# Feed-forward stage: new order of the convolution taps, halo copies, GELU and look-ahead maxima on ScalarE and VectorE

A Trainium2 kernel in raw Bass, reviewed for correctness before it was run.

## The reference

~~~python
import numpy as np
import jax
import jax.numpy as jnp
def _softmax(x, axis=-1):
    return jax.nn.softmax(x, axis=axis)
def _gelu(x):
    return jax.nn.gelu(x, approximate=True)
def _silu(x):
    return jax.nn.silu(x)
def _sigmoid(x):
    return jax.nn.sigmoid(x)
def _layernorm(x, axis=-1, eps=1e-5):
    m = jnp.mean(x, axis=axis, keepdims=True)
    v = jnp.var(x, axis=axis, keepdims=True)
    return (x - m) / jnp.sqrt(v + eps)
def _scatter_add(tgt, idx, src, axis=0):
    return tgt.at[idx].add(src)
def _segment_sum(src, seg, n):
    return jax.ops.segment_sum(src, seg, n)
kernel_name = 'mk_conv_seq_d2_conv_nhwc192_eb567d'
def setup_inputs(seed: int = 0):
    np.random.seed(seed)
    _w = jnp.asarray
    def _rec_inputs():
        import jax
        import jax.numpy as jnp
        _gk = jax.random.key(seed)
        x = -0.0001538 + 1 * jax.random.normal(jax.random.fold_in(_gk, 1), (8, 64, 64, 192), jnp.float32)
        return x
    x = _rec_inputs()
    def _L0_conv_setup():
        import jax, jax.numpy as jnp
        import numpy as np
        C = 192
        RATIO = 8
        DQK = C // RATIO
        DV = C // RATIO
        B, H, W = (8, 64, 64)
        key = jax.random.key(seed)
        ks = jax.random.split(key, 5)
        tensor = jax.random.normal(ks[0], (B, H, W, C), dtype=jnp.float32)
        w_q = jax.random.normal(ks[1], (C, DQK), dtype=jnp.float32) * (1.0 / np.sqrt(C))
        w_k = jax.random.normal(ks[2], (C, DQK), dtype=jnp.float32) * (1.0 / np.sqrt(C))
        w_v = jax.random.normal(ks[3], (C, DV), dtype=jnp.float32) * (1.0 / np.sqrt(C))
        w_o = jax.random.normal(ks[4], (DV, C), dtype=jnp.float32) * (1.0 / np.sqrt(DV))
        gamma = jnp.float32(0.1)
        return {'tensor': tensor, 'w_q': w_q, 'w_k': w_k, 'w_v': w_v, 'w_o': w_o, 'gamma': gamma}
    _L0_conv_all = _L0_conv_setup()
    _L0_conv_in = {k: v for k, v in _L0_conv_all.items() if k in ('w_q', 'w_k', 'w_v', 'w_o', 'gamma', )}
    del _L0_conv_all
    def _L1_conv_setup():
        import jax, jax.numpy as jnp
        import numpy as np
        from jax import lax
        B, H, W, C = (32, 64, 64, 192)
        DIN = 2 * C
        EPS = 1e-05
        def _scan_dir(x, d):
            b, h, w, c = x.shape
            if d == 0:
                return x.reshape(b, h * w, c)
            if d in (1, 2):
                return x.transpose(0, 2, 1, 3).reshape(b, w * h, c)
            return jnp.flip(x, axis=2).transpose(0, 2, 1, 3).reshape(b, w * h, c)
        def _seq_block(s, fc1_w, fc1_b, conv_w, conv_b, fc2_w, fc2_b):
            h = jnp.einsum('blc,dc->bld', s, fc1_w) + fc1_b
            hc = h.transpose(0, 2, 1)
            hc = lax.conv_general_dilated(hc, conv_w, window_strides=(1,), padding=[(1, 1)], dimension_numbers=('NCH', 'OIH', 'NCH'), feature_group_count=conv_w.shape[0])
            hc = hc + conv_b[None, :, None]
            h = jax.nn.gelu(hc.transpose(0, 2, 1), approximate=False)
            return jnp.einsum('bld,cd->blc', h, fc2_w) + fc2_b
        key = jax.random.key(seed)
        ks = jax.random.split(key, 12)
        s = 0.02
        return {'x': jax.random.normal(ks[0], (B, H, W, C), dtype=jnp.float32), 'norm_w': jnp.ones((C,), jnp.float32), 'norm_b': jnp.zeros((C,), jnp.float32), 'sel_w1': jax.random.normal(ks[1], (16, 4), jnp.float32) * 0.5, 'sel_b1': jnp.zeros((16,), jnp.float32), 'sel_w2': jax.random.normal(ks[2], (4, 16), jnp.float32) * 0.5, 'sel_b2': jnp.zeros((4,), jnp.float32), 'fc1_w': jax.random.normal(ks[3], (DIN, C), jnp.float32) * s, 'fc1_b': jnp.zeros((DIN,), jnp.float32), 'conv_w': jax.random.normal(ks[4], (DIN, 1, 3), jnp.float32) * 0.3, 'conv_b': jnp.zeros((DIN,), jnp.float32), 'fc2_w': jax.random.normal(ks[5], (C, DIN), jnp.float32) * s, 'fc2_b': jnp.zeros((C,), jnp.float32)}
    _L1_conv_all = _L1_conv_setup()
    _L1_conv_in = {k: v for k, v in _L1_conv_all.items() if k in ('norm_w', 'norm_b', 'sel_w1', 'sel_b1', 'sel_w2', 'sel_b2', 'fc1_w', 'fc1_b', 'conv_w', 'conv_b', 'fc2_w', 'fc2_b', )}
    del _L1_conv_all
    return {
        "x": x,
        "L0_conv_w_q": _L0_conv_in["w_q"],
        "L0_conv_w_k": _L0_conv_in["w_k"],
        "L0_conv_w_v": _L0_conv_in["w_v"],
        "L0_conv_w_o": _L0_conv_in["w_o"],
        "L0_conv_gamma": _L0_conv_in["gamma"],
        "L1_conv_norm_w": _L1_conv_in["norm_w"],
        "L1_conv_norm_b": _L1_conv_in["norm_b"],
        "L1_conv_sel_w1": _L1_conv_in["sel_w1"],
        "L1_conv_sel_b1": _L1_conv_in["sel_b1"],
        "L1_conv_sel_w2": _L1_conv_in["sel_w2"],
        "L1_conv_sel_b2": _L1_conv_in["sel_b2"],
        "L1_conv_fc1_w": _L1_conv_in["fc1_w"],
        "L1_conv_fc1_b": _L1_conv_in["fc1_b"],
        "L1_conv_conv_w": _L1_conv_in["conv_w"],
        "L1_conv_conv_b": _L1_conv_in["conv_b"],
        "L1_conv_fc2_w": _L1_conv_in["fc2_w"],
        "L1_conv_fc2_b": _L1_conv_in["fc2_b"],
    }
def reference(x, L0_conv_w_q, L0_conv_w_k, L0_conv_w_v, L0_conv_w_o, L0_conv_gamma, L1_conv_norm_w, L1_conv_norm_b, L1_conv_sel_w1, L1_conv_sel_b1, L1_conv_sel_w2, L1_conv_sel_b2, L1_conv_fc1_w, L1_conv_fc1_b, L1_conv_conv_w, L1_conv_conv_b, L1_conv_fc2_w, L1_conv_fc2_b):
    import jax
    import jax.numpy as jnp
    def _L0_conv_ref(tensor, w_q, w_k, w_v, w_o, gamma):
        import jax, jax.numpy as jnp
        import numpy as np
        C = 192
        RATIO = 8
        DQK = C // RATIO
        DV = C // RATIO
        B, H, W = (8, 64, 64)
        b, h, w, c = tensor.shape
        L = h * w
        q = jnp.einsum('bhwc,cd->bhwd', tensor, w_q).reshape(b, L, DQK)
        k = jnp.einsum('bhwc,cd->bhwd', tensor, w_k).reshape(b, L, DQK)
        v = jnp.einsum('bhwc,cd->bhwd', tensor, w_v).reshape(b, L, DV)
        scores = jnp.einsum('bqd,bkd->bqk', q, k)
        beta = jax.nn.softmax(scores, axis=-1)
        attn = jnp.einsum('bqk,bkd->bqd', beta, v).reshape(b, h, w, DV)
        out = gamma * jnp.einsum('bhwd,dc->bhwc', attn, w_o)
        return out + tensor
    def _L1_conv_ref(x, norm_w, norm_b, sel_w1, sel_b1, sel_w2, sel_b2, fc1_w, fc1_b, conv_w, conv_b, fc2_w, fc2_b):
        import jax, jax.numpy as jnp
        import numpy as np
        from jax import lax
        B, H, W, C = (32, 64, 64, 192)
        DIN = 2 * C
        EPS = 1e-05
        def _scan_dir(x, d):
            b, h, w, c = x.shape
            if d == 0:
                return x.reshape(b, h * w, c)
            if d in (1, 2):
                return x.transpose(0, 2, 1, 3).reshape(b, w * h, c)
            return jnp.flip(x, axis=2).transpose(0, 2, 1, 3).reshape(b, w * h, c)
        def _seq_block(s, fc1_w, fc1_b, conv_w, conv_b, fc2_w, fc2_b):
            h = jnp.einsum('blc,dc->bld', s, fc1_w) + fc1_b
            hc = h.transpose(0, 2, 1)
            hc = lax.conv_general_dilated(hc, conv_w, window_strides=(1,), padding=[(1, 1)], dimension_numbers=('NCH', 'OIH', 'NCH'), feature_group_count=conv_w.shape[0])
            hc = hc + conv_b[None, :, None]
            h = jax.nn.gelu(hc.transpose(0, 2, 1), approximate=False)
            return jnp.einsum('bld,cd->blc', h, fc2_w) + fc2_b
        b, h, w, c = x.shape
        mu = x.mean(-1, keepdims=True)
        var = ((x - mu) ** 2).mean(-1, keepdims=True)
        xn = (x - mu) / jnp.sqrt(var + EPS) * norm_w + norm_b
        g = xn.mean(-1)[:, None]
        gp = jnp.pad(g, ((0, 0), (0, 0), (1, 1), (1, 1)), mode='reflect')
        grad_h = jnp.abs(gp[:, :, :, 2:] - gp[:, :, :, :-2])
        grad_v = jnp.abs(gp[:, :, 2:, :] - gp[:, :, :-2, :])
        sh = grad_h.mean(axis=(2, 3))
        sv = grad_v.mean(axis=(2, 3))
        scores = jnp.concatenate([sh, sv, (sh + sv) / 2, jnp.abs(sh - sv)], axis=1)
        hid = jax.nn.relu(scores @ sel_w1.T + sel_b1)
        logits = hid @ sel_w2.T + sel_b2
        dir_idx = jnp.argmax(logits, axis=-1)
        outs = []
        for d in range(4):
            seq = _scan_dir(xn, d)
            proc = _seq_block(seq, fc1_w, fc1_b, conv_w, conv_b, fc2_w, fc2_b)
            outs.append(proc.reshape(b, h, w, c))
        stacked = jnp.stack(outs)
        sel = stacked[dir_idx, jnp.arange(b)]
        return x + sel
    def _gn(v, G=32, eps=1e-5):
        B_, H_, W_, C_ = v.shape
        g = v.reshape(B_, H_, W_, G, C_ // G)
        m = jnp.mean(g, axis=(1, 2, 4), keepdims=True)
        s = jnp.var(g, axis=(1, 2, 4), keepdims=True)
        return ((g - m) / jnp.sqrt(s + eps)).reshape(v.shape)
    def _ln_c(v, eps=1e-6):
        m = jnp.mean(v, axis=-1, keepdims=True)
        s = jnp.var(v, axis=-1, keepdims=True)
        return (v - m) / jnp.sqrt(s + eps)
    def _ln_t(v, eps=1e-5):
        m = jnp.mean(v, axis=-1, keepdims=True)
        s = jnp.var(v, axis=-1, keepdims=True)
        return (v - m) / jnp.sqrt(s + eps)
    def _to_tokens(v):
        B_, H_, W_, C_ = v.shape
        return v.reshape(B_, H_ * W_, C_)
    def _from_tokens(t, like):
        return t.reshape(like.shape)
    x = _L0_conv_ref(x, L0_conv_w_q, L0_conv_w_k, L0_conv_w_v, L0_conv_w_o, L0_conv_gamma)
    x = _L1_conv_ref(x, L1_conv_norm_w, L1_conv_norm_b, L1_conv_sel_w1, L1_conv_sel_b1, L1_conv_sel_w2, L1_conv_sel_b2, L1_conv_fc1_w, L1_conv_fc1_b, L1_conv_conv_w, L1_conv_conv_b, L1_conv_fc2_w, L1_conv_fc2_b)
    return x
_drawn_inputs = setup_inputs
def setup_inputs(seed=0):
    import zlib
    import numpy as np
    out = dict(_drawn_inputs(seed))
    spreads = {'L1_conv_norm_w': (1.0, 0.6),
     'L1_conv_norm_b': (0.0, 0.8),
     'L1_conv_sel_b1': (0.0, 0.1),
     'L1_conv_sel_b2': (0.0, 0.1),
     'L1_conv_fc1_b': (0.0, 0.697),
     'L1_conv_conv_b': (0.0, 0.421),
     'L1_conv_fc2_b': (0.0, 0.1)}
    factors = {}
    for name, (base, spread) in spreads.items():
        noise = np.random.default_rng([zlib.crc32(name.encode()), seed]).standard_normal(out[name].shape)
        drawn = base * np.exp(spread * noise) if base else spread * noise
        out[name] = jnp.asarray(drawn.astype(out[name].dtype))
    for name, factor in factors.items():
        out[name] = (out[name] * factor).astype(out[name].dtype)
    return out
~~~

## The kernel before

This version passed the check below.

Parts that the change does not touch are left out, as marked.

~~~python
import concourse.bass as bass
from concourse import mybir
from contextlib import ExitStack
F32 = mybir.dt.float32
F32R = mybir.dt.float32r
I32 = mybir.dt.int32
ALU = mybir.AluOpType
ACT = mybir.ActivationFunctionType
AX = mybir.AxisListType
P = 128
B, HH, WW, C = 8, 64, 64, 192
L = HH * WW
HC = C // 2
D = C // 8
DIN = 2 * C
M1 = DIN // P
CH = 512
NCH = L // CH
TC = CH // P
NT = L // P
G = 32
WARM = 4
RW = CH // WW
NQ = NT // WARM
PS_SLOTS = 8
LN_EPS = 1e-5
OW = C + 1
QT = 4
FIRST = TC + 2
AHEAD = FIRST * QT
PAIRS = NT * QT
N_STEPS = 15
N_SETUP = 7 + M1 + 2 + 2 + 1
N_DIR = 17
def conv_seq_two_layers(nc, x, wqkv, wo, gamma, nwb, nwc, nbc, nb0, sw1, sb1, sw2, sb2,
                        fc1, fc1b, cw, cb, fc2, fc2b, consts, out):
    ctx = ExitStack()
    with ctx:
        def sb(name, shape, dt=F32):
            return ctx.enter_context(nc.sbuf_tensor(name, shape, dt))
        def sem(name):
            return ctx.enter_context(nc.semaphore(name))
# ... lines 43 to 46 left out
        WQKV = sb("WQKV", [HC, 2, 3 * G])
        WO = sb("WO", [P, OW])
        gam = sb("gam", [P, 1])
        NWB = sb("NWB", [P, C])
        NWC = sb("NWC", [HC, 2])
        NBC = sb("NBC", [HC, 2])
# ... lines 53 to 55 left out
        CW = sb("CW", [P, M1, 3])
        CB = sb("CB", [P, M1])
# ... lines 58 to 63 left out
        RANK = sb("RANK", [1, 4])
        nbm = sb("nbm", [P, 1])
        XL = sb("XL", [P, 2, TC, C])
        XTC = sb("XTC", [HC, 2, 2, CH])
        QA = sb("QA", [P, L], F32R)
        KA = sb("KA", [P, L], F32R)
        VT = sb("VT", [G, 2, CH])
        V = sb("V", [P, NT, G])
        QC = sb("QC", [P, FIRST * P], F32R)
        MP = sb("MP", [P, FIRST, QT])
        NM = sb("NM", [P, TC])
        PE_ = sb("PE_", [P, PS_SLOTS, CH])
        PVS = sb("PVS", [P, CH])
        XR = sb("XR", [P, TC, C])
        RS = sb("RS", [P, 2])
        X1 = sb("X1", [P, NT, C])
        ST = sb("ST", [P, TC, 6])
        CST = sb("CST", [P, 5, TC])
        TMP = sb("TMP", [P, 6, TC])
        nmr = sb("nmr", [P, TC])
        rstd = sb("rstd", [P, TC])
        XN = sb("XN", [P, TC, C])
        GW = sb("GW", [P, TC, C])
        GS = sb("GS", [P, NT])
        GG = sb("GG", [P, NT])
        DV = sb("DV", [P, NT])
        SA = sb("SA", [P, 2])
        XNT = sb("XNT", [HC, 2, L])
        HB = sb("HB", [P, 2, M1, CH + 2])
        T = sb("T", [P, 2, M1, CH])
        SC = sb("SC", [1, 4])
        HID = sb("HID", [1, 16])
        LG = sb("LG", [1, 4, 16])
        LO = sb("LO", [1, 4])
        MX = sb("MX", [1, 1])
        EQ = sb("EQ", [1, 4])
        DF = sb("DF", [1, 1])
        DI = sb("DI", [1, 1], I32)
        PS = ctx.enter_context(nc.psum_tensor("PS", [P, 8, CH], F32))
# ... lines 103 to 169 left out
        NW = len(loads)
# ... lines 171 to 177 left out
        def _(sp):
# ... lines 179 to 193 left out
            def first_tiles(n):
                sp.wait_ge(parts_copied[0], n * 64 + 64)
                sp.dma_start(QC[:, :].bitcast(F32), QA[:, 0:FIRST * P].bitcast(F32)).then_inc(first_loaded, 16)
            def prepare(n):
                for c in range(2, NCH):
# ... lines 199 to 208 left out
            def first_window(b):
                sp.wait_ge(s1_done, b * PAIRS + AHEAD)
                for t in range(FIRST, FIRST + 4):
                    load_query(t, t % 4)
            def residual(b, j):
                sp.wait_ge(x1_ready, b * (2 * NCH) + j * 2 + 2)
                sp.dma_start(XR[:, :, :], chunk_of(x_t, b, j)).then_inc(xr_loaded, 16)
            def attend(b, j, tiles):
                for k in range(tiles):
                    sp.wait_ge(s1_done, b * PAIRS + j * (4 * QT) + (AHEAD + (k + 1) * QT))
                    load_query(j * 4 + (FIRST + 4 + k), (FIRST + k) % 4)
                    if k == 1:
                        residual(b, j)
# ... lines 222 to 283 left out
                pool.wait_ge(gs_ready, b * NCH + c + 1)
                pool.tensor_tensor(GW[:, :, :], XN[:, :, :], NWB[:, :].unsqueeze(1).broadcast_to([P, TC, C]),
                                   ALU.mult).then_inc(gw_ready, 1)
                xv = X1[:, bass.ds(c * TC, TC), :]
                pool.tensor_tensor(xv, xv, B2[:, :].unsqueeze(1).broadcast_to([P, TC, C]), ALU.add).then_inc(x1b_ready, 1)
            def attention(b):
                with pool.Fori(0, NCH - 1) as c:
                    statistics(b, c)
                    weigh(b, c)
            with pool.Fori(0, B - 1) as b:
                attention(b)
                statistics(b, NCH - 1)
                weigh(b, NCH - 1)
            attention(B - 1)
            statistics(B - 1, NCH - 1)
            weigh(B - 1, NCH - 1)
        @block.scalar
        def _(act):
            act.wait_ge(wload, 16 * NW)
            act.wait_ge(wb1, 1)
            for m in range(M1):
                nc.scalar.activation(FB1[:, m:m + 1], PS[:, 0, m:m + 1], ACT.Identity,
                                     bias=FB1[:, m:m + 1]).then_inc(setup, 1)
            def copy_xt(n, c):
                act.wait_ge(xt_done, n * NCH + (c + 3))
                act.wait_ge(proj_done, n * NCH + (c + 1))
                nc.scalar.activation(XTC[:, c % 2, 0, :], PS[0:HC, 2 * (c % 2), :], ACT.Copy).then_inc(xtc_a, 1)
            def high_parts(n, c):
                act.wait_ge(proj_done, n * NCH + (c + 3))
                cols = slice(c * CH, (c + 1) * CH)
                nc.scalar.activation(VT[:, c % 2, :], PS[2 * G:3 * G, 4 + c % 2, :], ACT.Copy)
                nc.scalar.activation(QA[0:G, cols], PS[0:G, 4 + c % 2, :], ACT.Copy)
                nc.scalar.activation(KA[G:2 * G, cols], PS[G:2 * G, 4 + c % 2, :], ACT.Copy).then_inc(high_done, 1)
            def copy_sums(b, j):
                act.wait_ge(pv_done, b * (NCH * NQ) + j * NQ + (NQ + 2))
                act.wait_ge(o_done, b * (2 * NCH) + j * 2 + 2)
                nc.scalar.activation(PVS[:, :], PS[:, 6, :], ACT.Copy).then_inc(pvs_ready, 1)
            def copy_xnt(b, c, k):
                act.wait_ge(xnt_done, b * (2 * NCH) + c * 2 + (k + 3))
                nc.scalar.activation(XNT[:, k, :].rearrange("p (w h) -> p w h", h=HH)[:, :, bass.ds(c * RW, RW)],
                                     PS[0:HC, 7, :].rearrange("p (h w) -> p w h", w=WW), ACT.Copy).then_inc(xnt_a, 1)
            def normalise(b, j, t):
                if t == 0:
                    act.wait_ge(rstd_ready, b * NCH + j + 2)
                    act.wait_ge(xnt_done, b * (2 * NCH) + j * 2 + 2)
                    act.wait_ge(gw_ready, b * NCH + j + 1)
                nc.scalar.activation(XN[:, t, :], X1[:, bass.ds(j * TC + t, 1), :].rearrange("p a c -> p (a c)"),
                                     ACT.Identity, bias=nmr[:, t:t + 1], scale=rstd[:, t:t + 1]).then_inc(xn_ready, 1)
            def turn(b, n):
                if b is not None:
                    copy_sums(b, NCH - 1)
                if n is not None:
                    copy_xt(n, 0)
                for c in range(NCH):
                    if n is not None:
                        if c < NCH - 1:
                            copy_xt(n, c + 1)
                        high_parts(n, c)
                    if b is not None:
                        if c == 3:
                            for t in range(TC):
                                normalise(b, NCH - 1, t)
                        if c in (4, 5):
                            copy_xnt(b, NCH - 1, c - 4)
            def maximum_row(b, j):
                act.wait_ge(mrow_done, b * NCH + j + 1)
                nc.scalar.activation(QA[0:1, bass.ds(j * CH, CH)], PS[0:1, 7, :], ACT.Copy).then_inc(qm_ready, 1)
            def attend(b, j, with_max, with_out):
                for t in range(NT):
                    if t % WARM == 0:
                        act.wait_ge(pv_done, b * (NCH * NQ) + j * NQ + (t // WARM + 1))
                    act.wait_ge(s2_done, b * (NCH * NT) + j * NT + (t + 1))
                    nc.scalar.activation(PE_[:, t % PS_SLOTS, :], PS[:, score_bank(j, t), :], ACT.Exp).then_inc(exp_done, 1)
                    if with_out:
                        if t == 3:
                            copy_sums(b, j - 1)
                        if t in (19, 21, 23, 25):
                            normalise(b, j - 1, (t - 19) // 2)
                        if t in (27, 31):
                            copy_xnt(b, j - 1, 0 if t == 27 else 1)
                    if with_max and t == 17:
                        maximum_row(b, j + 1)
            def attention(b):
                maximum_row(b, 0)
                attend(b, 0, True, False)
                with act.Fori(1, NCH - 1) as j:
                    attend(b, j, True, True)
                attend(b, NCH - 1, False, True)
            def hidden_chunk(b, c, s):
                act.wait_ge(conv_done, b * NCH + c + 1)
                for m in range(M1):
                    act.wait_ge(fc1_done, b * (NCH * M1) + c * M1 + (m + 1))
                    nc.scalar.activation(HB[:, s, m, 1:CH + 1], PS[:, 3 + m, :], ACT.Identity,
                                         bias=FB1[:, m:m + 1]).then_inc(h_ready, 1)
            def middle_tap(b, c, s):
                act.wait_ge(fc2_done, b * (2 * NCH) + c * 2 + 2)
                act.wait_ge(h_ready, b * (NCH * M1) + c * M1 + 2 * M1)
                for m in range(M1):
                    ins = nc.scalar.activation(T[:, s, m, :], HB[:, s, m, 1:CH + 1], ACT.Identity,
                                               bias=CB[:, m:m + 1], scale=CW[:, m, 1:2])
                ins.then_inc(mid_ready, 1)
            def gelu(b, c, s):
                act.wait_ge(conv_done, b * NCH + c + 3)
                nc.scalar.activation(T[:, s], T[:, s], ACT.Gelu).then_inc(gelu_done, 1)
            def feed_forward(b):
                hidden_chunk(b, 0, 0)
                middle_tap(b, 0, 0)
                hidden_chunk(b, 1, 1)
                with act.Fori(0, NCH // 2 - 1) as i:
                    for u in range(2):
                        gelu(b, i * 2 + u, u)
                        middle_tap(b, i * 2 + (u + 1), 1 - u)
                        hidden_chunk(b, i * 2 + (u + 2), u)
                gelu(b, NCH - 2, 0)
                middle_tap(b, NCH - 1, 1)
                gelu(b, NCH - 1, 1)
            turn(None, 0)
            with act.Fori(0, B - 1) as b:
                attention(b)
                turn(b, b + 1)
                feed_forward(b)
            attention(B - 1)
            turn(B - 1, None)
            feed_forward(B - 1)
        @block.vector
        def _(dve):
            dve.wait_ge(wload, 16 * NW)
            nc.vector.tensor_scalar(WO[:, 0:C], WO[:, 0:C], gam[:, 0:1], None, ALU.mult).then_inc(setup, 1)
            nc.vector.tensor_reduce(nbm[:, :], NB0[:, :], AX.X, ALU.add).then_inc(wprep, 1)
            dve.wait_ge(wprep, 1)
            nc.vector.tensor_scalar(nbm[:, :], nbm[:, :], 1.0 / C, None, ALU.mult).then_inc(setup, 1)
            dve.wait_ge(wb1, 1)
            for k in range(2):
                nc.vector.tensor_scalar(W1[:, k, :], W1[:, k, :], NWC[:, k:k + 1], None, ALU.mult).then_inc(setup, 1)
            dve.sem_inc(setup, 1)
            dve.wait_ge(setup, N_SETUP)
            def copy_xt(n, c):
                dve.wait_ge(xt_done, n * NCH + (c + 3))
                dve.wait_ge(proj_done, n * NCH + (c + 1))
                nc.vector.tensor_copy(XTC[:, c % 2, 1, :], PS[0:HC, 2 * (c % 2) + 1, :]).then_inc(xtc_v, 1)
            def low_parts(n, c):
                cols = slice(c * CH, (c + 1) * CH)
                dve.wait_ge(high_done, n * NCH + (c + 1))
                nc.vector.tensor_tensor(QA[2 * G:3 * G, cols], PS[0:G, 4 + c % 2, :], QA[0:G, cols].bitcast(F32),
                                        ALU.subtract)
                nc.vector.scalar_tensor_tensor(KA[0:G, cols], PS[G:2 * G, 4 + c % 2, :], ident[G:2 * G, G:G + 1],
                                               KA[G:2 * G, cols].bitcast(F32), ALU.add, ALU.subtract).then_inc(low_done, 1)
            def copy_v(n, c):
                dve.wait_ge(vt_done, n * NCH + (c + 1))
                nc.vector.tensor_copy(V[:, c * TC:(c + 1) * TC, 0:D],
                                      PS[:, 6, 0:TC * G].rearrange("p (t e) -> p t e", e=G)[:, :, 0:D]).then_inc(v_ready, 1)
            def take_max(b, unit, tile, quarter, bank):
                dve.wait_ge(s1_done, b * PAIRS + unit + 1)
                if isinstance(quarter, int):
                    where = MP[:, tile, quarter:quarter + 1]
                else:
                    where = MP[:, tile, bass.ds(quarter, 1)]
                nc.vector.tensor_reduce(where, PS[:, bank:bank + 2, :], AX.XY, ALU.max).then_inc(max_done, 1)
            def join_max(b, j, units):
                dve.wait_ge(max_done, b * PAIRS + units + 2)
                nc.vector.tensor_reduce(NM[:, :], MP[:, 0:TC, :], AX.X, ALU.max, negate=True).then_inc(nm_ready, 1)
            def add_layer0(b, j, h):
                n = b * (2 * NCH) + j * 2
                if h == 0:
                    dve.wait_ge(xr_loaded, b * (16 * NCH) + j * 16 + 16)
                    dve.wait_ge(stored, b * (16 * NCH) + 16)
                dve.wait_ge(o_done, n + (h + 3))
                ov = PS[:, 7, 0:2 * OW].rearrange("p (t c) -> p t c", c=OW)
                nc.vector.reciprocal(RS[:, :], ov[:, :, C]).then_inc(rs_ready, 1)
                dve.wait_ge(rs_ready, n + (h + 1))
                for t in range(2):
                    ins = nc.vector.scalar_tensor_tensor(
                        X1[:, bass.ds(j * TC + (2 * h + t), 1), :].rearrange("p a c -> p (a c)"),
                        ov[:, t, 0:C], RS[:, t:t + 1], XR[:, 2 * h + t, :], ALU.mult, ALU.add)
                ins.then_inc(x1_ready, 1)
            def token_statistics(b, j, h):
                if h == 0:
                    dve.wait_ge(rstd_ready, b * NCH + j + 1)
                dve.wait_ge(x1_ready, b * (2 * NCH) + j * 2 + (h + 3))
                carry(dve)
                for t in range(2):
                    ins = nc.vector.bn_stats(ST[:, 2 * h + t, :],
                                             X1[:, bass.ds(j * TC + (2 * h + t), 1), :].rearrange("p a c -> p (a c)"))
                ins.then_inc(bn_done, 1)
            def sum_weighted(b, j):
                dve.wait_ge(gw_ready, b * NCH + j + 2)
                nc.vector.tensor_reduce(GS[:, bass.ds(j * TC, TC)], GW[:, :, :], AX.X, ALU.add).then_inc(gs_ready, 1)
            def attend(b, j, units, with_out):
                for u in range(max(units, 1)):
                    if u < units:
                        take_max(b, j * (4 * QT) + (AHEAD + u), (u // QT + FIRST) % 4, u % QT, 2 * (u % 2))
                    if with_out:
                        if u == 2 or units == 0:
                            add_layer0(b, j - 1, 0)
                        if u == 3 or units == 0:
                            token_statistics(b, j - 1, 0)
                        if u == 4 or units == 0:
                            add_layer0(b, j - 1, 1)
                        if u == 5 or units == 0:
                            token_statistics(b, j - 1, 1)
                    if u == 2 * QT - 1:
                        join_max(b, j + 1, j * (4 * QT) + (AHEAD + 2 * QT))
                        dve.wait_ge(nm_ready, b * NCH + j + 2)
                    if with_out and (u == min(14, units - 1) or units == 0):
                        sum_weighted(b, j - 1)
            def attention(b):
                attend(b, 0, 4 * QT, False)
                with dve.Fori(1, NCH - 2) as j:
                    attend(b, j, 4 * QT, True)
                attend(b, NCH - 2, 2 * QT, True)
                attend(b, NCH - 1, 0, True)
            step = [0]
            def link(b, ins):
                step[0] += 1
                ins.then_inc(dir_step, 1)
                dve.wait_ge(dir_step, b * N_DIR + step[0])
            def gradient_input(b):
                dve.wait_ge(gs_ready, b * NCH + (NCH + 1))
                nc.vector.tensor_scalar(GG[:, :], GS[:, :], 1.0 / C, nbm[:, 0:1], ALU.mult, ALU.add).then_inc(g_ready, 1)
            def gradient_sums(b):
                step[0] = 0
                dve.wait_ge(diff_done, b + 1)
                link(b, nc.vector.tensor_copy(DV[:, :], PS[:, 7, NT:2 * NT]))
                link(b, nc.vector.tensor_tensor(DV[:, 0:NT - 1], PS[:, 7, NT + 1:2 * NT], DV[:, 0:NT - 1], ALU.subtract))
                link(b, nc.vector.tensor_reduce(SA[:, 0:1], PS[:, 7, 0:NT], AX.X, ALU.add, apply_absolute_value=True))
                link(b, nc.vector.tensor_reduce(SA[:, 1:2], DV[:, 0:NT - 1], AX.X, ALU.add, apply_absolute_value=True))
                dve.sem_inc(sa_ready, 1)
            def choose_direction(b):
                dve.wait_ge(mean_done, b + 1)
                link(b, nc.vector.tensor_copy(SC[:, 0:2], PS[0:1, 7, 0:2]))
                link(b, nc.vector.tensor_scalar(SC[:, 2:3], SC[:, 0:1], SC[:, 1:2], 0.5, ALU.add, ALU.mult))
                link(b, nc.vector.tensor_scalar(SC[:, 3:4], SC[:, 0:1], SC[:, 1:2], None, ALU.subtract))
                link(b, nc.vector.scalar_tensor_tensor(SC[:, 3:4], SC[:, 3:4], -1.0, SC[:, 3:4], ALU.mult, ALU.max))
                for k in range(4):
                    link(b, nc.vector.scalar_tensor_tensor(HID[:, :], SW1[:, k, :], SC[:, k:k + 1],
                                                           SB1[:, :] if k == 0 else HID[:, :], ALU.mult, ALU.add))
                for k in range(4):
                    ins = nc.vector.scalar_tensor_tensor(LG[:, k, :], HID[:, :], 0.0, SW2[:, k, :], ALU.max, ALU.mult)
                link(b, ins)
                link(b, nc.vector.tensor_reduce(LO[:, :], LG[:, :, :], AX.X, ALU.add))
                link(b, nc.vector.tensor_tensor(LO[:, :], LO[:, :], SB2[:, :], ALU.add))
                link(b, nc.vector.tensor_reduce(MX[:, :], LO[:, :], AX.X, ALU.max))
                link(b, nc.vector.scalar_tensor_tensor(EQ[:, :], LO[:, :], MX[:, 0:1], RANK[:, :], ALU.is_equal, ALU.mult))
                assert step[0] == N_DIR, step[0]
                nc.vector.tensor_reduce(DF[:, :], EQ[:, :], AX.X, ALU.add).then_inc(dir_ready, 1)
                dve.wait_ge(dir_ready, b * 2 + 1)
                nc.vector.tensor_copy(DI[:, :], DF[:, :]).then_inc(dir_ready, 1)
            def turn(b, n):
                if n is not None:
                    copy_xt(n, 0)
                for c in range(NCH):
                    if n is not None:
                        if c < NCH - 1:
                            copy_xt(n, c + 1)
                        low_parts(n, c)
                        if c >= 1:
                            copy_v(n, c - 1)
                    if b is not None:
                        if c in (0, 1):
                            add_layer0(b, NCH - 1, c)
                            token_statistics(b, NCH - 1, c)
                        if c == 5:
                            sum_weighted(b, NCH - 1)
                            gradient_input(b)
                        if c == 6:
                            gradient_sums(b)
                        if c == 7:
                            choose_direction(b)
                if n is not None:
                    copy_v(n, NCH - 1)
            def halos(b, c, s):
                dve.wait_ge(h_ready, b * (NCH * M1) + c * M1 + 2 * M1)
                nc.vector.tensor_copy(HB[:, 1 - s, :, CH + 1:CH + 2], HB[:, s, :, 1:2])
                nc.vector.tensor_copy(HB[:, s, :, 0:1], HB[:, 1 - s, :, CH:CH + 1]).then_inc(halo, 1)
                dve.wait_ge(halo, b * (NCH + 1) + c + 1)
            def first_tap(b, c, s):
                dve.wait_ge(mid_ready, b * NCH + c + 1)
                for m in range(M1):
                    ins = nc.vector.scalar_tensor_tensor(T[:, s, m, :], HB[:, s, m, 0:CH], CW[:, m, 0:1], T[:, s, m, :],
                                                         ALU.mult, ALU.add)
                ins.then_inc(tap, 1)
            def last_tap(b, c, s):
                dve.wait_ge(tap, b * NCH + c + 1)
                for m in range(M1):
                    ins = nc.vector.scalar_tensor_tensor(T[:, s, m, :], HB[:, s, m, 2:CH + 2], CW[:, m, 2:3], T[:, s, m, :],
                                                         ALU.mult, ALU.add)
                ins.then_inc(conv_done, 1)
            def add_layer1(b, c):
                dve.wait_ge(x1b_ready, b * NCH + c + 1)
                for h in range(2):
                    dve.wait_ge(fc2_done, b * (2 * NCH) + c * 2 + (h + 5))
                    xv = X1[:, bass.ds(c * TC + 2 * h, 2), :]
                    ins = nc.vector.tensor_tensor(xv, PS[:, 6 + h, 0:2 * C].rearrange("p (t c) -> p t c", c=C), xv, ALU.add)
                ins.then_inc(out_ready, 1)
            def ahead(n, quarter, tiles):
                if n is not None:
                    for k in tiles:
                        take_max(n, quarter * FIRST + k, k, quarter, ahead_bank(quarter, k))
            def end_ahead(n):
                if n is not None:
                    join_max(n, 0, AHEAD)
                    dve.wait_ge(nm_ready, n * NCH + 1)
                    nc.vector.tensor_copy(MP[:, 0:FIRST - TC, :], MP[:, TC:FIRST, :]).then_inc(early_moved, 1)
                    dve.wait_ge(early_moved, n + 1)
            def feed_forward(b, n):
                nc.vector.memset(HB[:, 0, :, 0:1], 0.0).then_inc(halo, 1)
                ahead(n, 0, range(FIRST))
                halos(b, 1, 1)
                first_tap(b, 0, 0)
                last_tap(b, 0, 0)
                with dve.Fori(0, NCH // 2 - 1) as i:
                    for u in range(2):
                        ahead(n, i + 1, (3 * u,))
                        halos(b, i * 2 + (u + 2), u)
                        first_tap(b, i * 2 + (u + 1), 1 - u)
                        ahead(n, i + 1, (3 * u + 1,))
                        last_tap(b, i * 2 + (u + 1), 1 - u)
                        ahead(n, i + 1, (3 * u + 2,))
                        add_layer1(b, i * 2 + u)
                end_ahead(n)
                nc.vector.memset(HB[:, 1, :, CH + 1:CH + 2], 0.0).then_inc(halo, 1)
                dve.wait_ge(halo, b * (NCH + 1) + NCH + 1)
                first_tap(b, NCH - 1, 1)
                last_tap(b, NCH - 1, 1)
                add_layer1(b, NCH - 2)
                add_layer1(b, NCH - 1)
            turn(None, 0)
            for q in range(QT):
                ahead(0, q, range(FIRST))
            end_ahead(0)
            with dve.Fori(0, B - 1) as b:
                attention(b)
                turn(b, b + 1)
                feed_forward(b, b + 1)
            attention(B - 1)
            turn(B - 1, None)
            feed_forward(B - 1, None)
        @block.tensor
        def _(pe):
            pe.wait_ge(wload, 16 * NW)
            for m in range(M1):
                for k in range(2):
                    ins = nc.tensor.matmul(PS[:, 0, m:m + 1], W1[:, k, m * P:(m + 1) * P], NBC[:, k:k + 1],
                                           start=(k == 0), stop=(k == 1))
            ins.then_inc(wb1, 1)
            pe.wait_ge(setup, N_SETUP)
            for s, count in ((xt_done, 2), (xtc_a, 2), (xtc_v, 2), (proj_done, 2), (low_done, 2), (v_ready, 1),
                             (max_done, 2), (exp_done, 2), (pv_done, 2), (pvs_ready, 1), (o_done, 2), (x1_ready, 2),
                             (rstd_ready, 1), (xn_ready, 1), (gw_ready, 1), (gs_ready, 1), (xnt_done, 2), (h_ready, M1),
                             (conv_done, 2), (fc2_done, 4), (out_ready, 1), (stored, 16)):
                pe.sem_inc(s, count)
            def transpose_x(n, c):
                u = c % 2
                pe.wait_ge(xl_loaded[u], n * (8 * NCH) + (c // 2 + 1) * 16)
                pe.wait_ge(xtc_a, n * NCH + (c + 1))
                pe.wait_ge(xtc_v, n * NCH + (c + 1))
                for t in range(TC):
                    for k in range(2):
                        ins = nc.tensor.transpose(PS[0:HC, 2 * u + k, t * P:(t + 1) * P],
                                                  XL[:, u, t, k * HC:(k + 1) * HC], ident[:, :])
                ins.then_inc(xt_done, 1)
            def project(n, c):
                u = c % 2
                pe.wait_ge(low_done, n * NCH + (c + 1))
                pe.wait_ge(xtc_a, n * NCH + (c + 3))
                pe.wait_ge(xtc_v, n * NCH + (c + 3))
                for k in range(2):
                    ins = nc.tensor.matmul(PS[0:3 * G, 4 + u, :], WQKV[:, k, :], XTC[:, u, k, :],
                                           start=(k == 0), stop=(k == 1))
                ins.then_inc(proj_done, 1)
            def v_by_key(n, c):
                pe.wait_ge(high_done, n * NCH + (c + 1))
                pe.wait_ge(v_ready, n * NCH + (c + 1))
                for t in range(TC):
                    ins = nc.tensor.matmul(PS[:, 6, t * G:(t + 1) * G], VT[:, c % 2, t * P:(t + 1) * P],
                                           ident[0:G, 0:G], start=True, stop=True)
                ins.then_inc(vt_done, 1)
            def scores_for_max(b, unit, slot, quarter, bank, free):
                pe.wait_ge(max_done, b * PAIRS + unit + free)
                for h in range(2):
                    if isinstance(quarter, int):
                        keys = KA[:, (2 * quarter + h) * CH:(2 * quarter + h + 1) * CH]
                    else:
                        keys = KA[:, bass.ds(quarter * (2 * CH) + h * CH, CH)]
                    ins = nc.tensor.matmul(PS[:, bank + h, :], QC[:, slot * P:(slot + 1) * P], keys, start=True, stop=True)
                ins.then_inc(s1_done, 1)
            def scores_ahead(n, quarter, tiles):
                for k in tiles:
                    scores_for_max(n, quarter * FIRST + k, k, quarter, ahead_bank(quarter, k),
                                   1 if isinstance(quarter, int) and quarter == 0 else 2)
            def maximum_row(b, j):
                pe.wait_ge(nm_ready, b * NCH + j + 1)
                for t in range(TC):
                    ins = nc.tensor.transpose(PS[0:1, 7, t * P:(t + 1) * P], NM[:, t:t + 1], ident[:, :])
                ins.then_inc(mrow_done, 1)
            def output_projection(b, j, h):
                if h == 0:
                    pe.wait_ge(pvs_ready, b * NCH + j + 2)
                    pe.wait_ge(xnt_a, b * (2 * NCH) + j * 2)
                pe.wait_ge(x1_ready, b * (2 * NCH) + j * 2 + (h + 2))
                for t in range(2):
                    ins = nc.tensor.matmul(PS[:, 7, t * OW:(t + 1) * OW], PVS[:, (2 * h + t) * P:(2 * h + t + 1) * P],
                                           WO[:, :], start=True, stop=True)
                ins.then_inc(o_done, 1)
            def transpose_xn(b, j, k):
                if k == 0:
                    pe.wait_ge(x1_ready, b * (2 * NCH) + j * 2 + 4)
                    if isinstance(j, int):
                        pe.wait_ge(qm_ready, b * NCH + NCH)
                    else:
                        pe.wait_ge(qm_ready, b * NCH + j + 3)
                    pe.wait_ge(xn_ready, b * NT + j * TC + (TC + 1))
                else:
                    pe.wait_ge(xnt_a, b * (2 * NCH) + j * 2 + 1)
                for t in range(TC):
                    ins = nc.tensor.transpose(PS[0:HC, 7, t * P:(t + 1) * P], XN[:, t, k * HC:(k + 1) * HC], ident[:, :])
                ins.then_inc(xnt_done, 1)
            def sums_quad(b, j, q):
                pe.wait_ge(exp_done, b * (NCH * NT) + j * NT + (WARM * q + WARM + 2))
                if q == 0:
                    pe.wait_ge(pvs_ready, b * NCH + j + 1)
                for g in range(WARM):
                    t = WARM * q + g
                    ins = nc.tensor.matmul(PS[g * G:(g + 1) * G, 6, :], V[:, t, :], PE_[:, t % PS_SLOTS, :],
                                           start=(q == 0), stop=(q == NQ - 1))
                ins.then_inc(pv_done, 1)
            def attend(b, j, units, with_out):
                pe.wait_ge(qm_ready, b * NCH + j + 1)
                def maxima(u):
                    if u < units:
                        slot = (u // QT + FIRST) % 4
                        if u % QT == 0:
                            pe.wait_ge(qt_loaded[slot], b * (16 * len(range(FIRST + u // QT, NT, 4))) + j * 16 + 16)
                        scores_for_max(b, j * (4 * QT) + (AHEAD + u), slot, u % QT, 2 * (u % 2), 1)
                for q in range(NQ):
                    for g in range(WARM):
# ... lines 720 to 780 left out
            def feed_forward(b, n):
# ... lines 782 to 791 left out
                direction = pe.value_load(DI[0:1, 0:1], min_val=0, max_val=15)
                def ahead(quarter, tiles):
                    if n is not None:
                        scores_ahead(n, quarter, tiles)
# ... lines 796 to 819 left out
                def project_out(c, s, between=()):
                    pe.wait_ge(gelu_done, b * NCH + c + 1)
                    pe.wait_ge(out_ready, b * NCH + c + 1)
                    for h in range(2):
# ... lines 824 to 829 left out
                        if h < len(between):
                            ahead(*between[h])
                if n is not None:
                    pe.wait_ge(max_done, n * PAIRS + (2 + 2))
                hidden(0)
                ahead(0, (2, 3))
                hidden(1)
                ahead(0, (4, 5))
                if n is not None:
                    for copied in parts_copied[1:]:
                        pe.wait_ge(copied, n * 64 + 64)
                        carry(pe)
                with pe.Fori(0, NCH // 2 - 1) as i:
                    hidden(i * 2 + 2)
                    ahead(i + 1, (0,))
                    project_out(i * 2, 0, ((i + 1, (1,)), (i + 1, (2,))))
                    hidden(i * 2 + 3)
                    ahead(i + 1, (3,))
                    project_out(i * 2 + 1, 1, ((i + 1, (4,)), (i + 1, (5,))))
                project_out(NCH - 2, 0)
# ... lines 850 to 857 left out
            for q in range(QT):
                pe.wait_ge(parts_copied[q], 64)
                scores_ahead(0, q, range(FIRST))
            with pe.Fori(0, B - 1) as b:
                attention(b)
# ... lines 863 to 867 left out
def kernel(**inputs):
# ... lines 869 to 904 left out
    for name, v in arrays.items():
        v = np.ascontiguousarray(v)
        given[f"in_{name}"] = v
        args[name] = nc.dram_tensor(f"in_{name}", v.shape, mybir.dt.from_np(v.dtype), kind="ExternalInput").ap()
    out = nc.dram_tensor("out_x", (B, L, C), F32, kind="ExternalOutput").ap()
# ... lines 910 to 913 left out
~~~

## The change

The change pipelines the depthwise convolution of the feed-forward stage one chunk deeper. ScalarE computes the middle tap of chunk c+1 before the GELU of chunk c. VectorE can then run a chunk's first tap one step early, leaving only the halo copy and the last tap on the path to the next GELU. The look-ahead maxima are regrouped around this, and their join moves between the last two residual additions to fill a wait.

~~~diff
--- before.py
+++ after.py
@@ -390,13 +390,13 @@
                 middle_tap(b, 0, 0)
                 hidden_chunk(b, 1, 1)
                 with act.Fori(0, NCH // 2 - 1) as i:
                     for u in range(2):
+                        middle_tap(b, i * 2 + (u + 1), 1 - u)
                         gelu(b, i * 2 + u, u)
-                        middle_tap(b, i * 2 + (u + 1), 1 - u)
                         hidden_chunk(b, i * 2 + (u + 2), u)
+                middle_tap(b, NCH - 1, 1)
                 gelu(b, NCH - 2, 0)
-                middle_tap(b, NCH - 1, 1)
                 gelu(b, NCH - 1, 1)
             turn(None, 0)
             with act.Fori(0, B - 1) as b:
                 attention(b)
@@ -586,27 +586,27 @@
                     nc.vector.tensor_copy(MP[:, 0:FIRST - TC, :], MP[:, TC:FIRST, :]).then_inc(early_moved, 1)
                     dve.wait_ge(early_moved, n + 1)
             def feed_forward(b, n):
                 nc.vector.memset(HB[:, 0, :, 0:1], 0.0).then_inc(halo, 1)
-                ahead(n, 0, range(FIRST))
+                ahead(n, 0, (0, 1, 2, 3))
+                first_tap(b, 0, 0)
                 halos(b, 1, 1)
-                first_tap(b, 0, 0)
                 last_tap(b, 0, 0)
+                ahead(n, 0, (4, 5))
+                first_tap(b, 1, 1)
                 with dve.Fori(0, NCH // 2 - 1) as i:
                     for u in range(2):
-                        ahead(n, i + 1, (3 * u,))
+                        ahead(n, i + 1, (3 * u, 3 * u + 1))
                         halos(b, i * 2 + (u + 2), u)
-                        first_tap(b, i * 2 + (u + 1), 1 - u)
-                        ahead(n, i + 1, (3 * u + 1,))
                         last_tap(b, i * 2 + (u + 1), 1 - u)
                         ahead(n, i + 1, (3 * u + 2,))
                         add_layer1(b, i * 2 + u)
-                end_ahead(n)
+                        first_tap(b, i * 2 + (u + 2), u)
                 nc.vector.memset(HB[:, 1, :, CH + 1:CH + 2], 0.0).then_inc(halo, 1)
                 dve.wait_ge(halo, b * (NCH + 1) + NCH + 1)
-                first_tap(b, NCH - 1, 1)
                 last_tap(b, NCH - 1, 1)
                 add_layer1(b, NCH - 2)
+                end_ahead(n)
                 add_layer1(b, NCH - 1)
             turn(None, 0)
             for q in range(QT):
                 ahead(0, q, range(FIRST))
~~~

## The check

The check is the build for the chip, then a run in the instruction-level simulator with its race detector on. The run must end, and the outputs must be finite and agree with the reference within bounds. The ways it can end:

A. it passes
B. a data race: two accesses to the same memory (SBUF, PSUM or DRAM) that nothing orders, a PSUM bank conflict among them
C. a semaphore race: a wait that different increments can meet, or an increment or clear that is not ordered with a wait and can change what the wait sees
D. deadlock or hang: instructions wait on each other for ever, whether the build finds the cycle, the simulator stops, or the run times out
E. NaN or inf turns up in an output or on the way
F. wrong values: finite, but they differ from the reference by more than the check allows
G. a read of memory that was never written or still holds another tile's data, or an access out of bounds
H. the build refuses the kernel: no space, an operand or instruction that the hardware rules do not allow, or a check of the builder such as low-precision accumulation
I. the chip stops the program with an error

## The review, before the run

Values used: NCH = 8, M1 = 3. The ScalarE and VectorE loops run i = 0..2, so k = 2i+u covers 0..5.

**Deadlock, one step k.**
- PE runs hidden(k+2), scores 3u, fc2(k) half 0, scores 3u+1, fc2(k) half 1, scores 3u+2.
- VectorE now takes maxima 3u and 3u+1 before `halos`, so it needs fc2(k) half 0, hence gelu(k).
- gelu(k) follows mid(k+1) on ScalarE. It needs last_tap(k), finished one step earlier, or before the loop for k = 0.
- mid(k+1) needs fc2(k-1) and h_ready(k+1), both earlier.
- first_tap(k+2) needs mid(k+2), which needs fc2(k), already consumed by add_layer1(k).
- In the tail, mid(7) needs fc2(5), and gelu(6) needs last_tap(6) from k = 5. No cycle found.
- Delaying maxima 4 and 5 of quarter 0 is safe. They need hidden(1), which PE issues before those scores.

**Counts.**
- `halo` gains 1 + 7 + 1 = 9 per batch, matching `b * (NCH + 1)`.
- `tap`, `mid_ready`, `gelu_done` and `conv_done` still rise in chunk order 0..7, and each wait names its own chunk, except that hidden_chunk(c) waits for last_tap(c-2).

**T.** `middle_tap` overwrites slot c%2 after `fc2_done, b * (2 * NCH) + c * 2 + 2`. With the initial 4, that means chunk c-2 has been read. Safe.

**HB body.** hidden_chunk(c) waits for last_tap(c-2), which still follows halos(c-1). Safe.

**HB right halo.** first_tap reads columns 0..CH-1, so running it before column CH+1 is filled is harmless. last_tap still follows the `halo` wait.

**HB left halo, chunks 1..7.** halos(c) ends with a `halo` wait before first_tap(c). Safe.

**HB left halo, chunk 0: the doubtful place.**
- `nc.vector.memset(HB[:, 0, :, 0:1], 0.0).then_inc(halo, 1)` writes column 0, and `first_tap(b, 0, 0)` reads `HB[:, s, m, 0:CH]`, which includes it.
- Previously halos(1, 1) stood between them. Its `dve.wait_ge(halo, b * (NCH + 1) + c + 1)` demands b*9+2, which covers the memset. Now first_tap(0, 0) comes first and waits only for `mid_ready`.
- For b = 0..6 another chain happens to cover it. Maxima 0 and 1 retire after the memset. PE waits for `max_done, n * PAIRS + (2 + 2)` before hidden(0). Then fc1_done, h_ready and mid_ready lead back to VectorE.
- For b = 7, `feed_forward(B - 1, None)` makes `ahead` empty, and PE skips that wait under `if n is not None`. The visible chain behind mid_ready then reaches back only to choose_direction, before the memset. No visible wait consumes the `halo` increment before the tap.
- Program order on VectorE is all that remains. The Trainium skill's VectorE performance-modes page says the drain does not make a same-engine read-after-write safe and that a semaphore does. This kernel follows that everywhere visible: `link`, `rs_ready`, `tap`, and the closing memset's own `halo` wait.
- A detector based on semaphore ordering should report write against read on HB slot 0, column 0. The simulated value would probably be right.

**Closing memset.** Column CH+1 of slot 1 was last read by last_tap(5). That is ordered through conv_done, hidden_chunk(7) and halos(7). Safe.

**end_ahead.** All 24 maxima are issued by then. NM and MP keep their waits, and the next attention starts later. Safe.

**PSUM.** Score banks stay guarded by max_done, banks 3–5 by h_ready, and banks 6 and 7 by out_ready. `ahead_bank` and the body of PE's `hidden` are not shown, but neither is changed.

**Numerics, build.** Each chunk gets the same operations in the same order, with the same shapes and dtypes.

Least trust: first_tap(0, 0) in the last batch. The remaining doubt is whether the detector accepts same-engine program order.

A 0.20, B 0.71, C 0.02, D 0.03, E 0.005, F 0.02, G 0.005, H 0.005, I 0.005

Forecast: B.

## The result

The version failed with a data race.

~~~text
RaceCondition: Single-core race (core 0)
READ(HB) without proper synchronization with prior op WRITE(HB) which is DVE instruction #2806, but this READ is only synchronized with DVE instructions through #2805.
Prior Instruction I-3636 : DVE Memset out=[dt.float32@HB_set:[[3084, 128], [514, 3]]] mode=Const constant=0  update:S[halo]++1
Current Instruction I-3638 : DVE TensorScalarPtr wait:S[mid_ready]>=57 out=[dt.float32@T_set:[[3072, 128], [1, 512]]] in=[dt.float32@HB_set:[[3084, 128], [1, 512]], dt.float32@CW_set:[[9, 128], [1, 1]], dt.float32@T_set:[[3072, 128], [1, 512]]] op0=AluOpType.mult reverse0=False op1=AluOpType.add reverse1=False apply_transpose=False is_tensor_scalar_addr=False is_scalar_tensor_tensor=True is_tensor_tensor_scan=False negate_second_output=False 
~~~

## The repair

A later version passed the same check. Against the failing version:

~~~diff
--- before.py
+++ after.py
@@ -582,18 +582,19 @@
             def end_ahead(n):
                 if n is not None:
                     join_max(n, 0, AHEAD)
                     dve.wait_ge(nm_ready, n * NCH + 1)
                     nc.vector.tensor_copy(MP[:, 0:FIRST - TC, :], MP[:, TC:FIRST, :]).then_inc(early_moved, 1)
                     dve.wait_ge(early_moved, n + 1)
             def feed_forward(b, n):
                 nc.vector.memset(HB[:, 0, :, 0:1], 0.0).then_inc(halo, 1)
                 ahead(n, 0, (0, 1, 2, 3))
+                dve.wait_ge(halo, b * (NCH + 1) + 1)
                 first_tap(b, 0, 0)
                 halos(b, 1, 1)
                 last_tap(b, 0, 0)
                 ahead(n, 0, (4, 5))
                 first_tap(b, 1, 1)
                 with dve.Fori(0, NCH // 2 - 1) as i:
                     for u in range(2):
                         ahead(n, i + 1, (3 * u, 3 * u + 1))
                         halos(b, i * 2 + (u + 2), u)
~~~

## Why

**The fault.** The change swapped two calls at the head of VectorE's `feed_forward`. `first_tap(b, 0, 0)` now stands before `halos(b, 1, 1)`. In front of both stands `nc.vector.memset(HB[:, 0, :, 0:1], 0.0).then_inc(halo, 1)`, which writes column 0 of HB slot 0. The tap reads `HB[:, s, m, 0:CH]` with s = 0, so column 0 is among its inputs.

**What used to order them.** `halos` ends with `dve.wait_ge(halo, b * (NCH + 1) + c + 1)`. The semaphore takes nine increments per batch: the opening memset, seven `halos` calls and the closing memset. It stands at 9b when a batch begins, at 9b + 1 after the memset, and at 9b + 2 after `halos(b, 1, 1)`. The wait in that call, with c = 1, asks for 9b + 2. It therefore covered the memset too, although its text speaks only of halos. After the swap the tap waits only on `mid_ready`.

**Which trip.** The reported read carries `wait:S[mid_ready]>=57`. `first_tap` waits for `b * NCH + c + 1`, and 57 = 7·8 + 0 + 1. So it is chunk 0 of the last batch, from `feed_forward(B - 1, None)`.

**Why the earlier batches were not reported.** For b = 0..6 a longer path covers the memset.
- VectorE runs `ahead(n, 0, (0, 1, 2, 3))` after it.
- PE waits for `max_done, n * PAIRS + (2 + 2)` before `hidden(0)`. With the two increments given at setup, that means two maxima of batch n have retired.
- From `hidden(0)` the order returns through `fc1_done`, `h_ready` and `mid_ready` to the tap.

In the last batch n is `None`. `ahead` issues nothing and PE skips the wait.

**How the message follows.** The memset is DVE instruction #2806, and the read is ordered only through #2805. In VectorE's code order, the last compute instruction before the memset is the copy to `DI` that ends `choose_direction`. PE loads `DI` in `feed_forward`, and a chain from there to `mid_ready` would reach exactly that copy. The wait in front of `value_load` is left out, so this match is an inference.

**The repair.** The one added line is `dve.wait_ge(halo, b * (NCH + 1) + 1)`. In the last batch it asks for 64. The semaphore stands at 63 before the memset, so only the memset's own increment can satisfy the wait. That increment belongs to the memset instruction itself, so the wait is a true completion wait: a cure, not a silenced check. It cannot hang, because the increment comes from an earlier instruction of the same queue. In batches 0..6 it only repeats an order already there.

**What has nothing to do with it.** The repair leaves untouched ScalarE's middle taps moved ahead of the GELUs, the early first taps of chunks 1..7, the regrouped maxima and the later `end_ahead(n)`. The repaired version passes with all of them. The first taps of chunks 1..7 each follow a `halos` call with its own wait.

**Not settled.** The failing run does not show whether the values would have been right, since the race report came first.

## On a chip

The hazard is of a real kind: the Trainium skill's VectorE performance-modes page states that the drain does not make a same-engine read-after-write safe, and reports stale reads between consecutive VectorE instructions with no semaphore between them. If the tap did read early, it would see the left halo that slot 0 kept from chunk 6 of the previous batch, and the first token's convolution would be wrong. Harm looks unlikely, because the code puts PE's matmuls and ScalarE's activations before `mid_ready` while the memset covers only three elements per partition, but no chip run is shown.

## The review in hindsight

The forecast was right, and the report names the place the review trusted least. What decided it was asking what `halos(1, 1)` had supplied besides its copies: its wait for b*9+2 also covered the memset. The second step was tracing the replacement order separately for n = b + 1 and n = `None`. That separated batches 0..6, covered by the `max_done` chain, from the last batch, where `ahead` is empty and PE's wait sits under `if n is not None`.

The message bears out both: `mid_ready` at 57 is batch 7, chunk 0. The review's statement that the chain "reaches back only to choose_direction, before the memset" agrees with "through #2805". The doubt it kept, whether the detector accepts same-engine program order, could not be closed from the code alone; the run closed it. No real flaw shows in the rest.

## What to carry to other kernels

When calls on one engine are reordered, list every wait inside the call that moves later and ask which earlier instructions it covered besides its own. A cumulative threshold often orders more than its helper's name says. Then check the first and last trips apart, because a chain through optional work disappears where that work is absent. As the Trainium skill's VectorE performance-modes page states for the chip, and this detector enforces, being later in the same VectorE queue does not by itself make a read of what an earlier instruction wrote safe; look for the completion wait between them.
